# A change to a kernel

A Trainium2 kernel in raw Bass. Each change is traced through the code before it is run; then its result is given, and at the end why.

## The inputs

The reference program's inputs, by name, type and shape:

~~~text
x: float32 [12500, 64]
src: int32 [400000]
dst: int32 [400000]
edge_attr_64: float32 [400000, 64]
edge_type_16: int32 [400000]
L0_gnn_W: float32 [3, 16, 64, 64]
L0_gnn_W_root: float32 [3, 64, 64]
L0_gnn_bias: float32 [3, 64]
L1_gnn_Wf1: float32 [64, 64]
L1_gnn_bf1: float32 [64]
L1_gnn_Wf2: float32 [64, 64]
L1_gnn_bf2: float32 [64]
L1_gnn_Wl: float32 [64, 64]
L1_gnn_bl: float32 [64]
L1_gnn_gamma: float32 [64]
L1_gnn_beta: float32 [64]
~~~

## The kernel

This version passes the check below. Parts that the changes do not touch are left out, as marked.

~~~python
import concourse.bass as bass
from concourse import mybir
from contextlib import ExitStack
P = 128
N, D, R, E = 12500, 64, 16, 400000
LAYERS = 3
EPS = 1e-5
TILES = -(-N // P)
NP = TILES * P
FULL = N // P
REST = N - FULL * P
C = 5
# ... lines 13 to 28 left out
BANK = 512
# ... lines 30 to 35 left out
def gnn_program(nc, x, src, dst, edge_attr, edge_type, w_rel, w_root, bias,
# ... lines 37 to 46 left out
    with ctx:
# ... lines 48 to 72 left out
        ident = sb("ident", [P, P])
        ones = sb("ones", [P, P])
        before = sb("before", [P, P])
# ... lines 76 to 119 left out
        ps = ctx.enter_context(nc.psum_tensor("ps", [P, 8 * BANK], F32))
        def bank(b, width=BANK):
            return ps[:, b * BANK:b * BANK + width]
# ... lines 123 to 162 left out
        onehot_turned = psem("onehot_turned")
        onehot_t_ready = psem("onehot_t_ready")
# ... lines 165 to 197 left out
        with nc.Block() as block:
# ... lines 199 to 219 left out
            def _(dve):
# ... lines 221 to 227 left out
                nc.vector.tensor_scalar(ident[:, :], iota[:, :], part[:, 0:1], None, ALU.is_equal)
# ... lines 229 to 244 left out
        with nc.Block() as block:
            @block.tensor
            def _(pe):
                nc.tensor.matmul(bank(7), ones[0:1, :], base_f[:, 0:BANK], start=True, stop=True)
                nc.tensor.matmul(bank(6, NG - BANK), ones[0:1, :], base_f[:, BANK:NG], start=True, stop=True)
                for k, w in enumerate((wl_t, wf1_t, wf2_t)):
                    ins = nc.tensor.transpose(ps[0:D, 5 * BANK + k * D:5 * BANK + (k + 1) * D], wraw[:, k, :],
                                              ident[0:D, 0:D])
                ins.then_inc(turned, 1)
                n = 0
                for rows_f in (dst_rows, idx_rows):
                    v = rows_f.rearrange("q (b p c) -> q b p c", b=NB, c=C)
                    for b in range(NB):
                        for c in range(C):
                            if n >= 4:
                                pe.wait_ge(untangled, 1 + n - 3)
                            nc.tensor.transpose(bank(n % 4, GB), v[:, b, :, c], ident[0:GB, 0:GB]).then_inc(turned, 1)
                            n += 1
            @block.vector
            def _(dve):
# ... lines 265 to 269 left out
                for to in (norm, idx):
                    v = to[:, :].rearrange("p (b g c) -> p b g c", b=NB, c=C)
                    for b in range(NB):
                        for c in range(C):
                            dve.wait_ge(turned, n + 2)
                            nc.vector.tensor_copy(v[:, b, :, c], bank(n % 4, GB)).then_inc(untangled, 1)
# ... lines 276 to 279 left out
                nc.vector.tensor_tensor(lv[:, 0:BANK, :], dv[:, 0:BANK, :],
                                        bank(7).unsqueeze(2).to_broadcast([P, BANK, C]), ALU.subtract)
                link(dve, nc.vector.tensor_tensor(lv[:, BANK:NG, :], dv[:, BANK:NG, :],
                                                  bank(6, NG - BANK).unsqueeze(2).to_broadcast([P, NG - BANK, C]),
# ... lines 284 to 328 left out
        def count_pass():
            with nc.Block() as block:
                @block.vector
                def _(dve):
# ... lines 333 to 335 left out
                    def body(i, last):
                        for s in range(SLOTS):
                            if s + 1 < SLOTS:
                                operands(i, s + 1)
                            elif not last:
                                operands(i + 1, 0)
                            n = i * SLOTS + s
                            at = cnt[:, bass.ds(window(dve, i, s), W)]
                            dve.wait_ge(sum_ready, n + 1)
                            dve.wait_ge(sum_taken, n + 2)
                            nc.vector.tensor_tensor(at, at, ps[0:R, s * BANK:s * BANK + W], ALU.add).then_inc(sum_taken, 1)
                    dve.sem_inc(sum_taken, 2)
                    operands(0, 0)
                    with dve.Fori(0, ITERS - 1) as i:
                        body(i, False)
                    body(ITERS - 1, True)
# ... lines 352 to 402 left out
        def layer_pass(layer, first_round):
# ... lines 404 to 406 left out
            with nc.Block() as block:
# ... lines 408 to 427 left out
                def _(dve):
                    dve.sem_inc(sum_taken, SLOTS)
                    dve.sem_inc(filled_done, 1)
                    with dve.Fori(0, ITERS) as i:
                        for s in range(SLOTS):
# ... lines 433 to 457 left out
                            if rank:
                                dve.wait_ge(filled_done, n + 1)
                                nc.vector.tensor_tensor(place[:, :, :], bank(6, C * BK).rearrange(
# ... lines 461 to 470 left out
                            if count or rank:
                                dve.wait_ge(filled_done, n + 1)
                                nc.vector.tensor_tensor(filled[:, :], filled[:, :], bank(7, BK),
# ... lines 474 to 477 left out
                def _(pe):
                    with pe.Fori(0, ITERS) as i:
                        for s in range(SLOTS):
                            n = i * SLOTS + s
                            if count or rank:
                                pe.wait_ge(bucket_ready, n + 1)
                                pe.wait_ge(filled_done, n + 1)
                                if rank:
                                    nc.tensor.matmul(bank(6, C * BK), before_b[:, :], bucket_b[:, :, :].rearrange(
                                        "p c b -> p (c b)"), start=True, stop=False)
                                    for c in range(C - 1):
                                        nc.tensor.matmul(bank(6, C * BK)[:, (c + 1) * BK:C * BK].rearrange(
                                            "p (c b) -> p c b", b=BK), ones_b[:, :], bucket_b[:, c:c + 1, :].to_broadcast(
                                            [P, C - 1 - c, BK]), start=False, stop=(c == C - 2))
                                for c in range(C):
                                    ins = nc.tensor.matmul(bank(7, BK), ones_b[:, :], bucket_b[:, c, :],
                                                           start=(c == 0), stop=(c == C - 1))
                                ins.then_inc(bucket_sums, 1)
                            if first_layer:
                                pe.wait_ge(types_ready, n + 1)
                                for c in range(C):
                                    ins = nc.tensor.transpose(ps[0:R, 2 * BANK + c * P:2 * BANK + (c + 1) * P],
                                                              types[:, s, c, :], ident[:, :])
                                ins.then_inc(types_turned, 1)
                                at = cnt[:, bass.ds(window(pe, i, s), W)]
                                pe.wait_ge(types_t_ready, n + 1)
                                for c in range(C):
                                    ins = nc.tensor.matmul(ps[:, BANK + c * W:BANK + (c + 1) * W], types_t[:, c, :], at,
                                                           start=True, stop=True)
                                ins.then_inc(norms_ready, 1)
                            pe.wait_ge(weights_ready, n + 1)
                            pe.wait_ge(gathered[s], i * (16 * C) + 16 * C)
                            pe.wait_ge(sum_taken, n + SLOTS)
                            for c in range(C):
                                ins = nc.tensor.matmul(ps[0:D, 0:W], rows[:, s, c, :], onehot_w[:, s, c, :],
                                                       start=(c == 0), stop=(c == C - 1))
                            ins.then_inc(sum_ready, 1)
            clear_pass_sems()
        def message_pass(windowed):
            with nc.Block() as block:
                @block.sync
                def _(sp):
                    av = edge_attr.rearrange("(g p c) d -> g p (c d)", p=P, c=C)
                    def body(i, first):
                        for s in range(SLOTS):
                            n = i * SLOTS + s
                            if windowed:
                                row = window(sp, i, s)
                            if not first:
                                sp.wait_ge(scattered[s], i * (16 * C))
                            sp.dma_start(attr[:, s, :, :].rearrange("p c d -> p (c d)"),
                                         av[bass.ds(n, 1), :, :].rearrange("o p f -> p (o f)")
                                         ).then_inc(attr_ready[s], 16)
                            if windowed:
                                sp.dma_start(window_in[:, s, :], wxh[bass.ds(row, W), :]).then_inc(window_ready[s], 16)
                            else:
                                sp.dma_start(idx_ring[:, s, :], dst_idx[:, chunk_cols(i, s)]).then_inc(idx_ready[s], 16)
                            sp.dma_start(slot_ring[:, s, :], etf[:, chunk_cols(i, s)].bitcast(I32)
                                         ).then_inc(slots_ready[s], 16)
                    body(0, True)
                    with sp.Fori(1, ITERS) as i:
                        body(i, False)
                    for s in range(SLOTS):
                        sp.wait_ge(scattered[s], ITERS * 16 * C)
                @block.gpsimd
                def _(pool):
                    def gather(i, s):
                        pool.wait_ge(idx_ready[s], i * 16 + 16)
                        nc.gpsimd.sem_inc(pool_go, 1)
                        for c in range(C):
                            nc.gpsimd.indirect_dma_start(
                                out=rows[:, s, c, :], out_offset=None, in_=wxh,
                                in_offset=bass.IndirectOffsetOnAxis(ap=idx_ring[:, s, c:c + 1], axis=0),
                            ).then_inc(gathered[s], 16)
                    with pool.Fori(0, ITERS) as i:
                        if not windowed:
                            for s in range(SLOTS):
                                gather(i, s)
                        for s in range(SLOTS):
                            pool.wait_ge(slots_ready[s], i * 16 + 16)
                            pool.wait_ge(msg_ready, i * SLOTS + s + 2)
                            nc.gpsimd.sem_inc(pool_go, 1)
                            for c in range(C):
                                nc.gpsimd.indirect_dma_start(
                                    out=bucketed, in_=msgs[:, s, c, :], in_offset=None,
                                    out_offset=bass.IndirectOffsetOnAxis(ap=slot_ring[:, s, c:c + 1], axis=0),
# ... lines 564 to 572 stand in the diff
                        ins.then_inc(attr_turned, 1)
                    def turn_onehot(i, s):
                        if windowed:
                            pe.wait_ge(onehot_made, i * SLOTS + s + 1)
                            nc.tensor.sem_inc(pe_go, 1)
                            for c in range(C):
                                ins = nc.tensor.transpose(ps[0:W, 6 * BANK + c * P:6 * BANK + (c + 1) * P],
                                                          onehot[:, s, c, :], ident[:, :])
                            ins.then_inc(onehot_turned, 1)
                    def hidden(i, s):
                        pe.wait_ge(attr_t_ready, i * SLOTS + s + 1)
                        nc.tensor.sem_inc(pe_go, 1)
                        nc.tensor.matmul(ps[0:D, 4 * BANK:5 * BANK], wf1_t[:, :], attr_t[:, 0:BANK],
                                         start=True, stop=True)
                        nc.tensor.matmul(ps[0:D, 5 * BANK:4 * BANK + GE], wf1_t[:, :], attr_t[:, BANK:GE],
                                         start=True, stop=True).then_inc(hid_ready, 1)
                    def spread_window(i, s):
                        if windowed:
                            pe.wait_ge(onehot_t_ready, i * SLOTS + s + 1)
                            pe.wait_ge(window_ready[s], i * 16 + 16)
                            pe.wait_ge(wrows_ready, i * SLOTS + s + 1)
                            for c in range(C):
                                ins = nc.tensor.matmul(ps[:, c * D:(c + 1) * D], onehot_t[:, c * P:(c + 1) * P],
                                                       window_in[:, s, :], start=True, stop=True)
                            ins.then_inc(wrows_made, 1)
                    def filt(i, s):
                        pe.wait_ge(hid_t_ready, i * SLOTS + s + 1)
                        pe.wait_ge(msg_ready, i * SLOTS + s + 1)
                        for c in range(C):
# ... lines 602 to 608 stand in the diff
                            if s + 1 < SLOTS:
# ... lines 610 to 622 stand in the diff
                    act.sem_inc(wrows_ready, 1)
                    with act.Fori(0, ITERS) as i:
                        for s in range(SLOTS):
                            n = i * SLOTS + s
                            act.wait_ge(attr_turned, n + 1)
                            nc.scalar.copy(attr_t[:, :], ps[0:D, 2 * BANK:2 * BANK + GE]).then_inc(attr_t_ready, 1)
                            if windowed:
                                act.wait_ge(onehot_turned, n + 1)
                                nc.scalar.copy(onehot_t[:, :], ps[0:W, 6 * BANK:6 * BANK + GE]
                                               ).then_inc(onehot_t_ready, 1)
                            act.wait_ge(hid_ready, n + 1)
                            nc.scalar.activation(hid_t[0:D, :], ps[0:D, 4 * BANK:4 * BANK + GE], ACT.Silu,
                                                 bias=bf1_sb[:, 0:1]).then_inc(hid_t_ready, 1)
                            if windowed:
                                act.wait_ge(wrows_made, n + 1)
                                nc.scalar.copy(rows[:, s].rearrange("p c d -> p (c d)"), ps[:, 0:C * D]
                                               ).then_inc(wrows_ready, 1)
                @block.vector
                def _(dve):
                    def window_onehot(i, s):
                        if windowed:
                            make_onehot(i, s, False).then_inc(onehot_made, 1)
                    def body(i, first, last):
                        for s in range(SLOTS):
                            n = i * SLOTS + s
                            if s + 1 < SLOTS:
                                window_onehot(i, s + 1)
                            elif not last:
                                window_onehot(i + 1, 0)
                            nc.vector.tensor_scalar(lo_i[:, s, :], idx[:, chunk_cols(i, s)], 4, P - 1,
                                                    ALU.logical_shift_right, ALU.bitwise_and).then_inc(lo_made, 1)
                            if not first:
                                dve.wait_ge(scattered[s], i * (16 * C))
                            dve.wait_ge(lo_made, n + 1)
                            nc.vector.tensor_copy(msgs[:, s, :, D], lo_i[:, s, :])
                            dve.wait_ge(filt_ready, n + 1)
                            if windowed:
                                dve.wait_ge(wrows_ready, n + 2)
                            else:
                                dve.wait_ge(gathered[s], i * (16 * C) + 16 * C)
                            nc.vector.tensor_tensor(msgs[:, s, :, 0:D], ps[:, BANK:BANK + C * D].rearrange(
                                "p (c d) -> p c d", c=C), rows[:, s], ALU.mult).then_inc(msg_ready, 1)
                    dve.sem_inc(msg_ready, 1)
                    window_onehot(0, 0)
                    body(0, True, False)
                    with dve.Fori(1, ITERS - 1) as i:
                        body(i, False, False)
                    body(ITERS - 1, False, True)
            clear_pass_sems()
        def bucket_plan():
            flat = x1[:, :, :].rearrange("p t d -> p (t d)")
            thr = flat[:, 0:C]
            reach = flat[:, C:C + C * BK].rearrange("p (c b) -> p c b", c=C)
            at = C + C * BK
            whole = flat[:, at:at + BK]
            floor_c = flat[0:BK, at + BK:at + BK + 1]
            groups_c = flat[0:BK, at + BK + 1:at + BK + 2]
            last_c = flat[0:BK, at + BK + 2:at + BK + 3]
            groups_w = flat[0:BK, at + 2 * BK:at + 2 * BK + P]
            at += 2 * BK + P
            part_thr = flat[:, at:at + 1]
            at += 1
            giota_i = flat[0:BK, at:at + NSG].bitcast(I32)
            giota = flat[0:BK, at + NSG:at + 2 * NSG]
            begun = flat[0:BK, at + 2 * NSG:at + 3 * NSG]
            planned = sem("planned")
            with nc.Block() as block:
                @block.gpsimd
                def _(pool):
                    nc.gpsimd.iota(giota_i, pattern=[[1, NSG]], base=0, channel_multiplier=0).then_inc(iota_done, 1)
                @block.vector
                def _(dve):
                    link(dve, nc.vector.tensor_scalar(thr, iota[:, 0:C], float(GE), float(GE), ALU.mult, ALU.add))
                    link(dve, nc.vector.tensor_scalar(part_thr, part[:, :], float(GE * C), None,
                                                      ALU.mult))
                    link(dve, nc.vector.tensor_scalar(thr, thr, part_thr, None, ALU.add))
                    link(dve, nc.vector.tensor_tensor(reach, filled[:, :].unsqueeze(1).to_broadcast([P, C, BK]),
                                                      thr.unsqueeze(2).to_broadcast([P, C, BK]), ALU.is_ge))
                    link(dve, nc.vector.tensor_reduce(whole, reach.rearrange("p c b -> p b c"), axis=AX.X, op=ALU.add))
                    dve.sem_inc(planned, 1)
# ... lines 703 to 733 left out
        def bucket_pass():
            with nc.Block() as block:
# ... lines 736 to 755 left out
                def _(dve):
# ... lines 757 to 761 left out
                    def body(i, last):
                        for s in range(SITER):
                            if s + 1 < SITER:
                                place_onehot(i, s + 1)
                            elif not last:
                                place_onehot(i + 1, 0)
                            n = i * SITER + s
                            node = dve.value_load(base_s[0:1, bass.ds(n, 1)], min_val=0, max_val=NP - P)
                            at = agg[:, bass.ds(node, P)]
                            dve.wait_ge(sum_ready, n + 1)
                            dve.wait_ge(sum_taken, n + SITER)
                            nc.vector.tensor_tensor(at, at, ps[0:D, s * BANK:s * BANK + P], ALU.add).then_inc(sum_taken, 1)
                    dve.sem_inc(sum_taken, SITER)
                    place_onehot(0, 0)
                    with dve.Fori(0, NSG // SITER - 1) as i:
                        body(i, False)
                    body(NSG // SITER - 1, True)
# ... lines 779 to 825 left out
        def build(layer, centred):
            rel = layer < LAYERS
            last = 2
# ... lines 829 to 836 left out
            with nc.Block() as block:
                @block.scalar
                def _(act):
                    act.sem_inc(evac_s, 2)
                    with act.Fori(0, TILES // 2) as i:
                        for k in range(2):
# ... lines 843 to 851 left out
                            if rel:
                                act.wait_ge(tile_prod, t + 1)
                                act.wait_ge(tile_stored[k], i * 16 + 16)
                                nc.scalar.copy(rel_out[:, k, BANK:2 * BANK],
                                               bank(2 * k + 1)).then_inc(evac_s, 1)
                @block.vector
                def _(dve):
# ... lines 859 to 861 left out
                    with dve.Fori(0, TILES // 2) as i:
                        for k in range(2):
# ... lines 864 to 871 left out
                            nc.vector.tensor_copy(rel_out[:, k, 0:min(width, BANK)],
                                                  bank(2 * k, min(width, BANK)))
# ... lines 874 to 880 left out
                def _(pe):
                    ahead = 2 if centred else 0
                    with pe.Fori(0, TILES // 2) as i:
                        for k in range(2):
                            t = i * 2 + k
                            if centred:
                                pe.wait_ge(tile_in, t + 1)
                                nc.tensor.sem_inc(pe_go, 1)
                                nc.tensor.transpose(ps[0:D, (6 + k) * BANK:(6 + k) * BANK + P], rows_in[:, k, :],
                                                    ident[:, :]).then_inc(tile_turned, 1)
                            pe.wait_ge(tile_feat, t + 1 + ahead)
                            pe.wait_ge(evac_v, t + 1)
                            if rel:
                                pe.wait_ge(evac_s, t + 1)
                                for b in range(2):
                                    nc.tensor.matmul(bank(2 * k + b), feat[0:D, k, :],
# ... lines 897 to 900 left out
                            else:
                                nc.tensor.matmul(bank(2 * k, D), feat[:, k, :], wl_t[:, :],
# ... lines 903 to 918 left out
        def rows_of_agg(to, plus):
            with nc.Block() as block:
# ... lines 921 to 928 left out
                def _(pe):
                    with pe.Fori(0, TILES // 2) as i:
                        for k in range(2):
# ... lines 932 to 934 left out
                            nc.tensor.transpose(bank(k, D), feat[0:D, k, :], ident[0:D, 0:D]).then_inc(tile_turned, 1)
                @block.vector
                def _(dve):
                    dve.sem_inc(evac_v, 2)
                    with dve.Fori(0, TILES // 2) as i:
                        for k in range(2):
# ... lines 941 to 943 left out
                            if plus is None:
                                ins = nc.vector.tensor_copy(dst_ap, bank(k, D))
                            else:
                                ins = nc.vector.tensor_tensor(dst_ap, plus[:, bass.ds(t, 1), :].rearrange(
                                    "p o d -> p (o d)"), bank(k, D), ALU.add)
# ... lines 949 to 1028 left out
~~~

## The check

Each version is built for the chip and then run in the instruction-level simulator with its race detector on. The run must end, and the outputs must be finite and agree with the reference within bounds. A version can fail by a data race, a semaphore race, a deadlock, NaN or inf, wrong values, a read of memory that it has not written, or a refusal by the build. The simulator fills memory that was never written with NaN and refuses most reads of bytes that still belong to an earlier tile.

## Change 1, to the kernel above

~~~diff
--- before.py
+++ after.py
@@ -564,9 +564,11 @@
                                 ).then_inc(scattered[s], 16)
                 @block.tensor
                 def _(pe):
-                    def turn(i, s):
+                    def turn(i, s, dense=0):
                         pe.wait_ge(attr_ready[s], i * 16 + 16)
                         nc.tensor.sem_inc(pe_go, 1)
+                        for _ in range(dense):
+                            nc.tensor.matmul(bank(2, P), ident[:, :], ident[:, :], start=True, stop=True)
                         for c in range(C):
                             ins = nc.tensor.transpose(ps[0:D, 2 * BANK + c * P:2 * BANK + (c + 1) * P],
                                                       attr[:, s, c, :], ident[:, :])
@@ -602,7 +604,7 @@
                             ins = nc.tensor.matmul(ps[:, BANK + c * D:BANK + (c + 1) * D], hid_t[:, c * P:(c + 1) * P],
                                                    wf2_t[:, :], start=True, stop=True)
                         ins.then_inc(filt_ready, 1)
-                    def body(i, last):
+                    def body(i, last, dense=0):
                         for s in range(SLOTS):
                             hidden(i, s)
                             spread_window(i, s)
@@ -610,13 +612,13 @@
                                 turn(i, s + 1)
                                 turn_onehot(i, s + 1)
                             elif not last:
-                                turn(i + 1, 0)
+                                turn(i + 1, 0, dense)
                                 turn_onehot(i + 1, 0)
                             filt(i, s)
                     turn(0, 0)
                     turn_onehot(0, 0)
                     with pe.Fori(0, ITERS - 1) as i:
-                        body(i, False)
+                        body(i, False, dense=16)
                     body(ITERS - 1, True)
                 @block.scalar
                 def _(act):
~~~

### Trace

1. The diff, hunk by hunk.
- Hunk 1: `turn` gains `dense=0`; after `nc.tensor.sem_inc(pe_go, 1)` it issues `dense` matmuls `ident.T @ ident` into `bank(2, P)`: PSUM bank 2, columns 0:128, partitions 0:128. No semaphore is added.
- Hunk 2: the PE `body` gains `dense=0`.
- Hunk 3: only `turn(i + 1, 0, dense)` receives it; the loop calls `body(i, False, dense=16)`. `turn(0, 0)`, `turn(i, s + 1)` and the last body keep 0.

2. Counts. `GE` is not printed; `av` groups `P * C` = 640 edges, and the five transposes cover `2 * BANK` to `2 * BANK + 640`, matching the copy `ps[0:D, 2 * BANK:2 * BANK + GE]`. Blocks c = 0..3 lie in bank 2, c = 4 in bank 3. E / 640 = 625 groups = `ITERS * SLOTS`; both constants are left out, so S stands for `SLOTS`.

3. Legality. `ident` is a [128, 128] SBUF tile, contraction 128, output 128 partitions by 128 fp32 columns, 512 bytes inside one bank, starting at partition 0. The Trainium skill, "PSUM — Partial Sum Buffer", allows one matmul up to 512 fp32 output columns in one bank. The dtype given by `sb` is left out; both operands are the same tile, so their dtypes agree. `ident` is written by `tensor_scalar(ident[:, :], iota[:, :], ...)` in the first block, long before `message_pass`, and nothing printed rewrites it.

4. Who else touches bank 2 in this pass? Writers: the `turn` transposes. Reader: ScalarE, `nc.scalar.copy(attr_t[:, :], ps[0:D, 2 * BANK:2 * BANK + GE]).then_inc(attr_t_ready, 1)`, after `act.wait_ge(attr_turned, n + 1)`. The others sit elsewhere: `spread_window` bank 0 (columns 0:320), `filt` and the VectorE multiply bank 1, `hidden` and Silu banks 4 and 5, one-hot banks 6 and 7.

5. Can the new matmuls overwrite bank 2 while ScalarE copies the previous group? They are issued in trip i at s = S-1, group n = i*S + S-1. Earlier in that slot `hidden(i, s)` runs `pe.wait_ge(attr_t_ready, i * SLOTS + s + 1)`, a wait for n+1.
- Trip 0: the wait is for S, the copies of groups 0..S-1.
- Trip i = 10: 11*S, groups up to 11*S-1.
- Trip `ITERS - 2`: (ITERS-1)*S.
- `body(ITERS - 1, True)`: `elif not last` is false, no matmuls.
The increment rides on the copy itself, so value n+1 means copy n has finished. `attr_t_ready` has that single printed source and starts each pass from `clear_pass_sems()`. The PE stream passes this wait before it issues the sixteen matmuls, which closes the write-after-read.

6. Can the copy of group n+1 start while the matmuls are in flight? It waits `attr_turned` >= n+2, raised by `ins.then_inc(attr_turned, 1)` on transpose c = 4 of this same `turn`. The Trainium skill, "TensorE: Matmul & The Clock Gate", states that MATMULs start and end in program order and that a transpose is a MATMUL, so the sixteen end before that increment. The count of `attr_turned` stays one per group.

7. PE neighbours. Before: `spread_window` matmuls into bank 0 when windowed, else `hidden` into banks 4 and 5. After: the transposes into bank 2. Are these writes from different row tiles into one bank? The matmul contracts over 128 partitions from partition 0, and the transpose input `attr[:, s, c, :]` also spans all 128; both take the full row range, so no row-tile pair arises. Sixteen writes to the same region follow the order of step 6.

8. Values. The matmuls leave an identity in columns 0:128, partitions 0:128. Transpose c = 0 then writes `ps[0:64, 2 * BANK:2 * BANK + 128]`. Does it add onto the identity? The PSUM page states that narrow-dtype transposes always overwrite and that `first_mm` writes overwrite; the flag `transpose` sets is not printed. `ps` is F32, and a four-byte transpose sets the written-bits on its own outputs, so these columns already have their bits set from group n in the unchanged kernel; results there are right only if the transpose overwrites set bits. The state it meets after the matmuls is the same: bits set. Each `start=True` clears bits of bank 2, not data, and no accumulation group is open there.

9. Leftovers. Partitions 64:128 of columns 0:128 keep finite identity values. ScalarE reads `ps[0:D]` only. A later printed user of bank 2: `bucket_pass` reads `ps[0:D, ...]`, below partition 64, its producers left out.

10. Waits. None is added or removed; `pe_go` increments are unchanged. No new cycle can form, and the run grows by 16*(ITERS-1) matmuls per pass.

11. Weighing. No step led to a fault. The riskiest new access is the write to bank 2 against ScalarE's copy of group n, closed by `pe.wait_ge(attr_t_ready, i * SLOTS + s + 1)` in `hidden`; the next copy is held by `attr_turned`. The filler product is overwritten where it is read, so outputs should be unchanged. The version is expected to pass.

Verdict before the run: it passes the check (chance of passing: 90 in 100).

### Result

The version passed the check. It also gave the right result on a Trainium2 chip.

## Why change 1 passed

A near version failed with a data race:

~~~text
PsumBankConflict: PSUM bank conflict (core 0): Activation READ(ps) and the earlier PE WRITE(ps) both use PSUM bank 7, partitions 0-31, and nothing orders them: the earlier instruction is PE instruction #29479 and engine Activation is only synchronized with PE instructions through #29470.
Prior Instruction I-6850 :  PE Matmult out=[dt.float32@ps_set+3712:[[4096, 128], [1, 128]]] in=[dt.float32@ident_set:[[128, 128], [1, 128]], dt.float32@ident_set:[[128, 128], [1, 128]]] start_tensor_calc=True stop_tensor_calc=True tile_size=(128, 128) tile_position=(0, 0) 
[cut]
~~~

From that version to this one:

~~~diff
--- before.py
+++ after.py
@@ -565,7 +565,9 @@
                 @block.tensor
                 def _(pe):
-                    def turn(i, s):
+                    def turn(i, s, dense=0):
                         pe.wait_ge(attr_ready[s], i * 16 + 16)
                         nc.tensor.sem_inc(pe_go, 1)
+                        for _ in range(dense):
+                            nc.tensor.matmul(bank(2, P), ident[:, :], ident[:, :], start=True, stop=True)
                         for c in range(C):
                             ins = nc.tensor.transpose(ps[0:D, 2 * BANK + c * P:2 * BANK + (c + 1) * P],
@@ -603,5 +605,5 @@
                                                    wf2_t[:, :], start=True, stop=True)
                         ins.then_inc(filt_ready, 1)
-                    def body(i, last):
+                    def body(i, last, dense=0):
                         for s in range(SLOTS):
                             hidden(i, s)
@@ -611,15 +613,11 @@
                                 turn_onehot(i, s + 1)
                             elif not last:
-                                turn(i + 1, 0)
+                                turn(i + 1, 0, dense)
                                 turn_onehot(i + 1, 0)
                             filt(i, s)
-                    def dense(n):
-                        for _ in range(n):
-                            nc.tensor.matmul(bank(7)[:, P:2 * P], ident[:, :], ident[:, :], start=True, stop=True)
                     turn(0, 0)
                     turn_onehot(0, 0)
                     with pe.Fori(0, ITERS - 1) as i:
-                        dense(12)
-                        body(i, False)
+                        body(i, False, dense=16)
                     body(ITERS - 1, True)
                 @block.scalar
~~~

The riskiest addition is sixteen writes to `bank(2, P)`, a bank ScalarE reads in `nc.scalar.copy(attr_t[:, :], ps[0:D, 2 * BANK:2 * BANK + GE])`. They lie between two waits. Before them, `hidden(i, s)` passes `pe.wait_ge(attr_t_ready, i * SLOTS + s + 1)`, so the previous copy has finished. After them, the last transpose raises `attr_turned`, which holds the next copy.

The near version wrote `bank(7)[:, P:2 * P]` at the top of the loop, offset 3712 = 7 × 512 + 128. The part of the message shown names ScalarE as the reader but not its instruction; the only printed ScalarE read in `message_pass` that reaches bank 7 is the copy `ps[0:W, 6 * BANK:6 * BANK + GE]`, which takes 128 columns of it. The waits ahead of that copy in its slot are on `attr_turned` and `onehot_turned`, both raised before `dense(12)` was issued, so nothing orders the two. The columns are disjoint, but the Trainium skill, "PSUM — Partial Sum Buffer", states that two engines collide per bank and 32-partition quadrant whatever the addresses, and the message agrees. In this version the bank 7 transposes issued in `body` follow `pe.wait_ge(onehot_t_ready, ...)` in `spread_window` and precede their own increment.

The trace in hindsight. Steps 5 and 6 decided it: the `attr_t_ready` wait in `hidden` before the filler, the `attr_turned` increment after it. One clause of step 8 does not hold as written: if the transposes carry the flag that clears written-bits, those for c = 1..3 clear the bits of columns 0:128 in bank 2, so these columns are not still set from group n and the state that c = 0 meets is not the same as before the change. The conclusion stands, because such a transpose overwrites whatever the bits are. Several steps rested on what is not printed: `GE` = 640 was inferred in step 2, the body of `clear_pass_sems()` was assumed in step 5, the transpose flag in step 8 and the producers in step 9 were unseen. The near version's message settles the dtype of `ident` as float32. The right result on the chip settles, for these inputs, that transpose c = 0 overwrites the identity and that the leftovers in partitions 64:128 reach no output.

To carry over. When filler matmuls are added to a PE stream, list every other engine that reads or writes the target PSUM bank in the 32-partition quadrants that the filler writes, disjoint columns included, and check that the filler falls after a wait on that engine's last access and before the increment that releases its next one.
